# A change to a kernel

A Trainium2 kernel in raw Bass. Each change is traced through the code before it is run; then its result is given, and at the end why.

## The inputs

From the reference program:

~~~python
kernel_name = 'mk_prb_d1_jaxref_r8_1df775'
_drawn_inputs = setup_inputs
def setup_inputs(seed: int=0):
    np.random.seed(seed)
    _w = jnp.asarray
    def _L0_attn_setup():
        import jax, jax.numpy as jnp
        import numpy as np
        B, T, D, H = (4, 256, 128, 16)
        HD = D // H
        EPS = 1e-05
        NEG = 10000000000.0
        key = jax.random.key(seed)
        k1, k2, k3 = jax.random.split(key, 3)
        return {'target': jax.random.normal(k1, (B, T, D), dtype=jnp.float32), 'w_qkv': jax.random.normal(k2, (D, 3 * D), dtype=jnp.float32) * 0.02, 'w_proj': jax.random.normal(k3, (D, D), dtype=jnp.float32) * (0.02 / np.sqrt(24.0)), 'b_proj': jnp.zeros((D,), dtype=jnp.float32), 'ln_gamma': jnp.ones((D,), dtype=jnp.float32), 'ln_beta': jnp.zeros((D,), dtype=jnp.float32)}
    _L0_attn_in = _L0_attn_setup()
    def _L0_ffn_setup():
        import jax, jax.numpy as jnp
        import numpy as np
        E, D, MULT, K = (8, 128, 4, 2)
        B, S = (4, 256)
        H = MULT * D
        key = jax.random.key(seed)
        k0, k1, k2, k3 = jax.random.split(key, 4)
        x = jax.random.normal(k0, (B, S, D), dtype=jnp.float32)
        Wr = jax.random.normal(k1, (E, D), dtype=jnp.float32) * D ** (-0.5)
        W1 = jax.random.normal(k2, (E, D, H), dtype=jnp.float32) * D ** (-0.5)
        b1 = jnp.zeros((E, H), dtype=jnp.float32)
        W2 = jax.random.normal(k3, (E, H, D), dtype=jnp.float32) * H ** (-0.5)
        b2 = jnp.zeros((E, D), dtype=jnp.float32)
        return {'x': x, 'Wr': Wr, 'W1': W1, 'b1': b1, 'W2': W2, 'b2': b2}
    _L0_ffn_in = _L0_ffn_setup()
    _d = {'L0_attn_target': _L0_attn_in['target'], 'L0_attn_w_qkv': _L0_attn_in['w_qkv'], 'L0_attn_w_proj': _L0_attn_in['w_proj'], 'L0_attn_b_proj': _L0_attn_in['b_proj'], 'L0_attn_ln_gamma': _L0_attn_in['ln_gamma'], 'L0_attn_ln_beta': _L0_attn_in['ln_beta'], 'L0_ffn_Wr': _L0_ffn_in['Wr'], 'L0_ffn_W1': _L0_ffn_in['W1'], 'L0_ffn_b1': _L0_ffn_in['b1'], 'L0_ffn_W2': _L0_ffn_in['W2'], 'L0_ffn_b2': _L0_ffn_in['b2']}
    _x0 = _d['L0_attn_target']
    _d['L0_attn_target'] = jax.random.normal(jax.random.fold_in(jax.random.key(seed), 1), (32, 256, 128), dtype=_x0.dtype)
    del _x0
    return _d
def setup_inputs(seed=0):
    import zlib
    import numpy as np
    out = dict(_drawn_inputs(seed))
    spreads = {'L0_attn_b_proj': (0.0, 0.1),
     'L0_attn_ln_gamma': (1.0, 0.2),
     'L0_attn_ln_beta': (0.0, 0.1),
     'L0_ffn_b1': (0.0, 0.544),
     'L0_ffn_b2': (0.0, 0.371)}
    factors = {'L0_attn_w_qkv': 8.0, 'L0_attn_w_proj': 8.0}
    for name, (base, spread) in spreads.items():
        noise = np.random.default_rng([zlib.crc32(name.encode()), seed]).standard_normal(out[name].shape)
        drawn = base * np.exp(spread * noise) if base else spread * noise
        out[name] = jnp.asarray(drawn.astype(out[name].dtype))
    for name, factor in factors.items():
        out[name] = (out[name] * factor).astype(out[name].dtype)
    return out
~~~

## The kernel

This version passes the check below. Parts that the changes do not touch are left out, as marked.

~~~python
from contextlib import ExitStack
import concourse.bass as bass
from concourse import mybir
F32 = mybir.dt.float32
F16 = mybir.dt.float16
BF16 = mybir.dt.bfloat16
I32 = mybir.dt.int32
U32 = mybir.dt.uint32
ALU = mybir.AluOpType
ACT = mybir.ActivationFunctionType
AX = mybir.AxisListType
P = 128
def attention_and_moe(nc, x, w_qkv, w_proj, b_proj, gamma, beta, w_router, w1, b1, w2, b2, out):
    B, T, D = x.shape
# ... lines 15 to 17 left out
    QT = T // P
    NT = B * QT
# ... lines 20 to 28 left out
    NS = B * T * 2 // S + E
# ... lines 30 to 33 left out
    assert D == P and QT == 2 and HD == 8 and G * J == H and ROWS == 4 * HD
    ctx = ExitStack()
    with ctx:
        def sb(name, shape, dt=F32):
            return ctx.enter_context(nc.sbuf_tensor(name, shape, dt))
        def sem(name):
            return ctx.enter_context(nc.semaphore(name))
        qk_rows = nc.dram_tensor("qk_rows", [2, 2, P, 4, T], F16).ap()
        parts_dram = nc.dram_tensor("parts_dram", [2 * B * T + NS * S, D], F32).ap()
        x_slots = nc.dram_tensor("x_slots", [NS * S, SW], F32).ap()
        x_all = sb("x_all", [P, NT, D])
        xn_rows = sb("xn_rows", [P, NT, SW])
        xn_all = xn_rows[:, :, 0:D]
        xnT16 = sb("xnT16", [P, B, 2, T], F16)
# ... lines 48 to 73 left out
        v_aug = sb("v_aug", [P, 2, QT, H, 32])
        shift = sb("shift", [P, QT, J, G])
# ... lines 76 to 79 left out
        o_n = sb("o_n", [P, QT, H, HD])
        o_nT = sb("o_nT", [P, T])
        xpb = sb("xpb", [P, QT, D])
        x2 = sb("x2", [P, QT, D])
        st2 = sb("st2", [P, QT, 6])
        mv2 = sb("mv2", [P, QT, 2])
        rstd2 = sb("rstd2", [P, QT])
        y2 = sb("y2", [P, QT, D])
        PIECES = E
        piece = (pieces_f32[:, 0, :], pieces_f32[:, 1, :])
# ... lines 90 to 129 left out
        hT_parts = probs[:, 2:4, :].bitcast(F16).rearrange("p b (w c s) -> p b w c s", w=2, s=S)
        Y_BUFS, DEST_BUFS = 4, 8
        y = o_T[:, :, :].rearrange("p b (t d) -> p b t d", d=D)
        spare_row = sb("spare_row", [P, NS * 2])
        dest = sb("dest", [P, DEST_BUFS, 2], I32)
        chosen = sb("chosen", [P, DEST_BUFS, 2, 2])
        LAST_CHUNKS, PART_BUFS = 8, 4
        LC = NT // LAST_CHUNKS
        parts = xn_rows[:, :, :].rearrange("p t d -> p (t d)")[:, 0:NT * D].rearrange("p (b t d) -> p b t d", b=PART_BUFS, d=2 * D)
        wide = [ctx.enter_context(nc.psum_tensor(f"wide{i}", [P, 1024], F32)) for i in range(2)]
        logits = wide[0][:, 0:NT * E].rearrange("p (t e) -> p t e", e=E)
        bank = {n: ctx.enter_context(nc.psum_tensor(f"bank_{n}", [P, 512], F32)) for n in ("maxA", "maxB", "head", "misc")}
        x_loaded = [sem(f"x_loaded{c}") for c in range(2 * CHUNKS)]
        weights_loaded = sem("weights_loaded")
        consts = sem("consts")
        prep = sem("prep")
        var_ready = sem("var_ready")
        rstd_ready = sem("rstd_ready")
        moments_ready = sem("moments_ready")
        normed_act = sem("normed_act")
        normed_dve = sem("normed_dve")
        xnT_filled = sem("xnT_filled")
        x_high = sem("x_high")
        x_low = sem("x_low")
        w_high = sem("w_high")
        w_low = sem("w_low")
        wrT_filled = sem("wrT_filled")
        wr_high = sem("wr_high")
        wr_low = sem("wr_low")
        logits_filled = sem("logits_filled")
        filled = {n: sem(f"filled_{n}") for n in ("wide0", "wide1", "maxA", "maxB", "head", "misc")}
        emptied = {n: sem(f"emptied_{n}") for n in filled}
        piece_loaded = [sem(f"piece_loaded{u}") for u in range(2)]
        piece_high = sem("piece_high")
        piece_low = sem("piece_low")
        qk_hi_ready = sem("qk_hi_ready")
        qk_high_ready = sem("qk_high_ready")
        rows_stored = sem("rows_stored")
        half_loaded = [sem(f"half_loaded{h}") for h in range(2)]
        shift_loaded = sem("shift_loaded")
        probs_ready = sem("probs_ready")
        rden_ready = sem("rden_ready")
        xpb_ready = sem("xpb_ready")
        st2_ready = sem("st2_ready")
# ... lines 174 to 180 stand in the diff
        fill_ready = sem("fill_ready")
        slots_filled = sem("slots_filled")
        less_top = sem("less_top")
        exp_router = sem("exp_router")
        route = sem("route")
        route_counts = sem("route_counts")
        packing = sem("packing")
        choosing = sem("choosing")
        sent = [sem(f"sent{u}") for u in range(2)]
        xg_loaded = [sem(f"xg_loaded{u}") for u in range(4)]
        xg_T_filled = sem("xg_T_filled")
        xg_T_high = sem("xg_T_high")
        xg_T_ready = sem("xg_T_ready")
        h_filled = sem("h_filled")
        h_ready = sem("h_ready")
        h_high = sem("h_high")
        h_high_2 = sem("h_high_2")
        h_parts_ready = sem("h_parts_ready")
        y_filled = sem("y_filled")
        b2_ready = sem("b2_ready")
        xg_used = sem("xg_used")
        y_ready = sem("y_ready")
        placed = [sem(f"placed{u}") for u in range(DEST_BUFS)]
        parts_loaded = [sem(f"parts_loaded{u}") for u in range(PART_BUFS)]
        parts_added = sem("parts_added")
        out_ready = sem("out_ready")
        out_stored = sem("out_stored")
        PROJECT, MAXIMA, SOFT, FINISH, LAST = range(5)
        SEND = SOFT
        STAGES = 5
        USES = [
            ("maxA", "m0", MAXIMA), ("maxB", "m1", MAXIMA), ("misc", "qk", PROJECT),
            ("head", "o1", FINISH), ("maxA", "m2", MAXIMA), ("maxB", "m3", MAXIMA),
            ("misc", "v", MAXIMA), ("maxA", "m4", MAXIMA), ("wide0", "s0", SOFT),
            ("maxB", "m5", MAXIMA), ("wide1", "s1", SOFT), ("misc", "oT0", FINISH),
            ("maxA", "m6", MAXIMA), ("maxB", "m7", MAXIMA), ("wide0", "s2", SOFT),
            ("misc", "oT1", FINISH), ("maxA", "m8", MAXIMA), ("maxB", "m9", MAXIMA),
            ("head", "onT", FINISH), ("wide1", "s3", SOFT), ("maxA", "m10", MAXIMA),
            ("wide0", "s4", SOFT), ("maxB", "m11", MAXIMA), ("head", "o0", SOFT),
            ("misc", "shift", MAXIMA), ("wide1", "s5", SOFT), ("head", "proj", FINISH),
        ]
        LAST_AFTER, SUM_AFTER, SEND_AFTER = "shift", "s0", ("m0", "s2")
        TAIL = 24
        assert (TAIL - STAGES + 1) % 2 == 0
        SCORES = [(0, (0,)), (0, (1,)), (1, (0, 1)), (0, (2,)), (0, (3,)), (1, (2, 3))]
        def has(s, stage):
            return 0 <= s - stage < B if isinstance(s, int) else True
        def use(s, what):
            name = next(n for n, w, _ in USES if w == what)
            mine = [(w, h) for n, w, h in USES if n == name]
            at = [w for w, h in mine if has(s, h)].index(what)
            per_stage = [(h, sum(x == h for _, x in mine)) for h in range(STAGES)]
            if isinstance(s, int):
                return name, at + sum(n * min(max(s - h, 0), B) for h, n in per_stage)
            return name, s * len(mine) + (at - sum(n * h for h, n in per_stage))
# ... lines 236 to 249 left out
        def later(eng, sem_, count, when):
            if when:
                eng.wait_ge(sem_, count)
        def beyond(s, n):
            return s > n if isinstance(s, int) else True
        def steps(eng, step, after=((), ()), first_tile=None, written_out=False):
# ... lines 256 to 266 left out
            for s in range(first_whole + count, B + STAGES - 1):
                if s == B + 2 and first_tile:
# ... lines 269 to 271 left out
        def experts_of(eng, i):
            return eng.value_load(packed_i[0:1, 0, bass.ds(i, 1)], min_val=0, max_val=(1 << FIELDS * BITS) - 1)
# ... lines 274 to 289 left out
        def pieces(s):
            if not isinstance(s, int):
                return ()
            return [i for i in range(PIECES) if s == TAIL + i + (i == PIECES - 1)]
# ... lines 294 to 301 left out
        def part_of(i, low):
            w, at = 2 * (2 * i // PIECES) + low, 2 * HID * (i % (PIECES // 2))
            return w_parts[:, w, at:at + 2 * HID]
# ... lines 305 to 309 left out
        BETA_PARTS = 8
# ... lines 311 to 328 left out
        def _(sp):
            xt = x.rearrange("b (t p) d -> p (b t) d", p=P)
            for c in range(2 * CHUNKS):
                cols = slice(c * TC // 2, (c + 1) * TC // 2)
                sp.dma_start(x_all[:, cols, :], xt[:, cols, :]).then_inc(x_loaded[c], 16)
            def load_piece(i):
                w = w1[2 * i:2 * i + 2].rearrange("e p h -> p e h") if i < PIECES // 2 else \
                    w2[2 * i - PIECES:2 * i + 2 - PIECES].rearrange("e (c p) d -> p (e c) d", p=P)
                sp.dma_start(piece[i % 2].rearrange("p (a b) -> p a b", b=w.shape[2]), w).then_inc(piece_loaded[i % 2], 16)
# ... lines 338 to 355 left out
            def step(s, par):
                for i in pieces(s):
# ... lines 358 to 360 left out
                if has(s, MAXIMA):
                    b = s - MAXIMA
                    if has(s - 1, SOFT):
# ... lines 364 to 370 left out
                if has(s, PROJECT):
# ... lines 372 to 377 left out
                    if has(s, SOFT):
# ... lines 379 to 383 left out
                if has(s, MAXIMA):
# ... lines 385 to 397 left out
            def tile(s, k, experts):
# ... lines 399 to 401 left out
                later(sp, xg_used, s * 2 - 6, beyond(s, 3))
                sp.nop(nofuse=True)
                sp.dma_start(xg[:, quad, :, :], x_slots[bass.ds(s * S, S), :].rearrange("(t p) d -> p t d", p=P)).then_inc(xg_loaded[quad], 16)
# ... lines 405 to 407 left out
            both = parts_dram[0:2 * B * T, :].rearrange("(t p c) d -> p t (c d)", p=P, c=2)
# ... lines 409 to 413 left out
        def _(pool):
# ... lines 415 to 446 left out
            pool.iota(spare_row[:, :], pattern=[[P, NS * 2]], base=2 * B * T, channel_multiplier=1,
                      allow_small_or_imprecise_dtypes=True).then_inc(consts, 1)
            pool.memset(fill[:, :, :], 0.0).then_inc(consts, 1)
            pool.wait_ge(consts, 24)
            pool.memset(fill[:, :, D + 1], NOWHERE).then_inc(fill_ready, 1)
            pool.memset(q_diag[:, 0, :, :, :], 0.0).then_inc(consts, 1)
            for c, (begin, end) in enumerate(MOMENTS):
                pool.wait_ge(var_ready, c + 1)
                pool.tensor_tensor(rstd[:, begin:end], var[:, begin:end], half[:, 0:end - begin], ALU.pow).then_inc(rstd_ready, 1)
                if c == 1:
                    pool.wait_ge(w_high, 1)
                    pool.tensor_tensor(w16[:, 1, :], wqkv[:, :], w16[:, 0, :], ALU.subtract).then_inc(w_low, 1)
                    pool.memset(q_diag[:, 1, :, :, :], 0.0).then_inc(consts, 1)
                elif c == 2:
                    pool.memset(v_aug[:, :, :, :, :], 0.0).then_inc(consts, 1)
                    pool.wait_ge(consts, 27)
                    pool.memset(v_aug[:, :, :, :, HD:HD + 1], 1.0).then_inc(consts, 1)
            for c in range(BETA_PARTS):
                tiles_ = slice(NT // BETA_PARTS * c, NT // BETA_PARTS * (c + 1))
                wait_normed(pool, 2 * c + 1)
                pool.tensor_tensor(x_all[:, tiles_, :], x_all[:, tiles_, :],
                                   beta_bc[:, :].rearrange("p (o d) -> p o d", o=1).to_broadcast([P, NT // BETA_PARTS, D]), ALU.add).then_inc(offset_ready, 1)
            def send_tile(t):
                for c in range(2):
                    pool.indirect_dma_start(out=x_slots, out_offset=bass.IndirectOffsetOnAxis(ap=slot_i[:, t, c:c + 1], axis=0),
                                            in_=xn_rows[:, t, :], in_offset=None).then_inc(sent[t % 2], 16)
            def mask(s, u):
                made(pool, s, f"s{u}")
                pool.nop(nofuse=True)
                n, width = (J, T) if SCORES[u][0] == 0 else (2 * J, P)
                part = probs[:, u, :].rearrange("p (j q) -> p j q", q=width)[:, :, 0:P]
                pool.affine_select(out=part, in_=part, compare_op=ALU.is_ge, fill=0.0, base=0,
                                   pattern=[[0, n], [1, P]], channel_multiplier=-1).then_inc(probs_ready, 1)
            def sums(s):
                b = s - FINISH
                if has(s - 1, FINISH):
                    made(pool, s - 1, "proj")
                pool.tensor_tensor(xpb[:, :, :], xn_all[:, bass.ds(b * QT, QT), :],
                                   bproj_bc[:, :].rearrange("p (o d) -> p o d", o=1).to_broadcast([P, QT, D]), ALU.add).then_inc(xpb_ready, 1)
            def step(s, par):
                if isinstance(s, int) and s == SEND:
                    pool.wait_ge(slots_filled, 256)
                    pool.wait_ge(route, ROUTE_DONE)
                for _, what, stage_ in USES:
                    if what[0] == "s" and what != "shift" and has(s, SOFT):
                        mask(s, int(what[1:]))
                    for t in sends(s, what):
# ... lines 494 to 504 stand in the diff
                    pool.tensor_tensor(rstd2[:, :], mv2[:, :, 1], half[:, 0:QT], ALU.pow).then_inc(rstd2_ready, 1)
            steps(pool, step, written_out=True)
            def tile(s, k, experts):
                if second(s):
                    of = (k - 2) % DEST_BUFS
                    pool.wait_ge(y_ready, s * 2 - 2)
                    pool.nop(nofuse=True)
                    for t in range(2):
                        pool.indirect_dma_start(out=parts_dram, out_offset=bass.IndirectOffsetOnAxis(ap=dest[:, of, t:t + 1].bitcast(U32), axis=0),
                                                in_=y[:, of % Y_BUFS, t, :], in_offset=None).then_inc(placed[of], 16)
            tiles(pool, tile, load=False)
        @block.scalar
        def _(act):
            act.dma_start(wqkv[:, :], w_qkv).then_inc(weights_loaded, 16)
            act.dma_start(wp[:, :], w_proj).then_inc(weights_loaded, 16)
            act.dma_start(wr[:, :], w_router).then_inc(weights_loaded, 16)
            act.dma_start(bproj_bc[:, :], b_proj.rearrange("(o d) -> o d", o=1).to_broadcast([P, D])).then_inc(weights_loaded, 16)
            act.dma_start(gamma_bc[:, :], gamma.rearrange("(o d) -> o d", o=1).to_broadcast([P, D])).then_inc(weights_loaded, 16)
            act.dma_start(beta_bc[:, :], beta.rearrange("(o d) -> o d", o=1).to_broadcast([P, D])).then_inc(weights_loaded, 16)
            act.wait_ge(weights_loaded, 96)
            act.activation(w16[:, 0, :], wqkv[:, :], ACT.Copy).then_inc(w_high, 1)
            act.wait_ge(wrT_filled, 1)
            act.activation(wr16[:, 0, :], bank["head"][:, 0:E], ACT.Copy, scale=ROUTER_SCALE).then_inc(wr_high, 1)
            def high_group(g):
                act.wait_ge(xnT_filled, g + 1)
                act.activation(part_of_group(g, 0), transposed(g)[:, :].rearrange("p (b q) -> p b q", b=2), ACT.Copy).then_inc(x_high, 1)
            def exp_of_logits():
                act.wait_ge(less_top, 2)
                act.activation(prob[:, :, :], prob[:, :, :], ACT.Exp, scale=1.0 / ROUTER_SCALE).then_inc(exp_router, 1)
                act.activation(top[:, 1, :], top[:, 1, :], ACT.Exp, scale=1.0 / ROUTER_SCALE).then_inc(exp_router, 1)
            def copy(s, what, dst, cols, rows=P, scale=1.0):
                ps, empty = full(act, s, what)
                act.activation(dst, ps[0:rows, 0:cols], ACT.Copy, scale=scale).then_inc(empty, 1)
            def exp(s, u):
                ps, empty = full(act, s, f"s{u}")
                act.activation(probs[:, u, :], ps[:, :], ACT.Exp, scale=SCALE).then_inc(empty, 1)
            def step(s, par):
                for _, what, stage_ in USES:
                    if not has(s, stage_):
                        pass
                    elif what == "qk":
                        ps, _ = full(act, s, what)
                        later(act, rows_stored, s * 16, beyond(s, 0))
                        act.activation(split[:, 0:5:4, :], ps[:, :].rearrange("p (c q) -> p c q", c=2), ACT.Copy).then_inc(qk_hi_ready, 1)
                    elif what == "v":
                        ps, empty = full(act, s, what)
                        act.activation(v_aug[:, 1 - par, :, :, 0:HD],
                                       ps[:, 0:QT * D].rearrange("p (t h d) -> p t h d", t=QT, h=H), ACT.Copy).then_inc(empty, 1)
                    elif what in ("o0", "o1"):
                        ps, empty = full(act, s, what)
                        half_ = int(what[1:])
                        act.activation(o_T[:, 2 * half_:2 * half_ + 2, :], ps[:, :], ACT.Copy).then_inc(empty, 1)
                    elif what == "onT":
                        copy(s, what, o_nT[:, :], T)
                    elif what == "shift":
# ... lines 560 to 574 stand in the diff
                    act.activation(hT[:, par, c, :], wide[par][:, S * c:S * (c + 1)], ACT.Gelu,
                                   bias=b1_all[:, bass.ds(e, 1), c:c + 1].rearrange("p a b -> p (a b)")).then_inc(h_ready, 1)
            def high_hidden(s, par, half_):
                cs = slice(HC // 2 * half_, HC // 2 * (half_ + 1))
                act.wait_ge(h_ready, s * HC + HC // 2 * (half_ + 1))
                act.activation(hT_parts[:, par, 0, cs, :], hT[:, par, cs, :], ACT.Copy).then_inc(h_high, 1)
            def tile(s, k, experts):
                quad = k % 4
                par = quad % 2
                if hides(s):
                    hidden(s - 1, 1 - par, expert_of(experts, k, 1), 0)
                if first(s):
                    act.wait_ge(xg_T_filled, s + 1)
                    act.activation(xgT[:, par, 0, :], bank[("maxA", "misc")[par]][:, 0:S], ACT.Copy).then_inc(xg_T_high, 1)
                if hides(s):
                    high_hidden(s - 1, 1 - par, 0)
                    hidden(s - 1, 1 - par, expert_of(experts, k, 1), 1)
                if second(s):
                    of = (k - 2) % DEST_BUFS
                    before = (k - 2 - Y_BUFS) % DEST_BUFS
                    later(act, placed[before], (s - k) * 4 + (32 if k >= 2 + Y_BUFS else 0), beyond(s, 1 + Y_BUFS))
                    act.wait_ge(xg_used, s * 2 - 2)
                    act.wait_ge(y_filled, s - 1)
                    for t in range(2):
                        act.activation(y[:, of % Y_BUFS, t, :], bank[("head", "maxB")[par]][:, D * t:D * (t + 1)], ACT.Copy,
                                       scale=chosen[:, of, t, 0:1]).then_inc(y_ready, 1)
            def first_tile():
                act.wait_ge(expert_weights, 32)
                act.wait_ge(packing, EXPERTS_PACKED)
                experts = experts_of(act, 0)
                tile(0, 0, experts)
                return experts
            for g in range(GROUPS):
                if g < ACT_GROUPS:
                    if 4 * g in [begin for begin, _ in MOMENTS]:
                        act.wait_ge(moments_ready, [begin for begin, _ in MOMENTS].index(4 * g) + 1)
                    for t in range(4 * g, 4 * g + 4):
                        ins = act.activation(xn_all[:, t, :], x_all[:, t, :], ACT.Identity, bias=offset[:, t:t + 1], scale=rstd[:, t:t + 1])
                    ins.then_inc(normed_act, 1)
                if g > 0:
                    high_group(g - 1)
                if g == EARLY_AFTER:
                    step(0, 0)
            high_group(GROUPS - 1)
            experts = steps(act, step, after=((), (exp_of_logits,)), first_tile=first_tile)
            tiles(act, tile, experts=experts, begun=1)
            for c in range(LAST_CHUNKS):
                act.wait_ge(out_ready, c + 1)
                act.dma_start(out.rearrange("b (t p) d -> p (b t) d", p=P)[:, LC * c:LC * (c + 1), :],
                              x_all[:, LC * c:LC * (c + 1), :]).then_inc(out_stored, 16)
            act.wait_ge(out_stored, 16 * LAST_CHUNKS)
        @block.vector
        def _(dve):
# ... lines 628 to 631 left out
            V.tensor_scalar(split[:, 7, :], split[:, 7, :], is_edge[:, :], SHIFT_UNIT, ALU.add, ALU.mult).then_inc(prep, 1)
            def normalise_group(g):
                for t in range(4 * g, 4 * g + 4):
                    ins = V.tensor_scalar(xn_all[:, t, :], x_all[:, t, :], mean[:, t:t + 1], rstd[:, t:t + 1], ALU.subtract, ALU.mult)
# ... lines 636 to 640 left out
            def low_router():
                dve.wait_ge(wr_high, 1)
                V.scalar_tensor_tensor(out=wr16[:, 1, :], in0=bank["head"][:, 0:E], scalar=ROUTER_SCALE, in1=wr16[:, 0, :],
                                       op0=ALU.mult, op1=ALU.subtract).then_inc(wr_low, 1)
            def tiles_moments(begin, end):
                for t in range(begin, end):
                    if t % 8 == 0:
                        dve.wait_ge(x_loaded[t // 8], 16)
                    V.bn_stats(stats[:, t, :], x_all[:, t, :]).then_inc(prep, 1)
            prep_count = 2
            def moments(c):
# ... lines 652 to 658 left out
                V.tensor_tensor(var[:, cols], se, so, ALU.add).then_inc(prep, 1)
                V.tensor_tensor(mean[:, cols], me, mo, ALU.add).then_inc(prep, 1)
                dve.wait_ge(prep, prep_count + 1)
                V.tensor_tensor(dev[:, cols], dev[:, cols], dev[:, cols], ALU.mult).then_inc(prep, 1)
                dve.wait_ge(prep, prep_count + 4)
                V.scalar_tensor_tensor(out=var[:, cols], in0=dev[:, cols], scalar=D / 4.0, in1=var[:, cols],
                                       op0=ALU.mult, op1=ALU.add).then_inc(prep, 1)
                dve.wait_ge(prep, prep_count + 5)
                V.scalar_tensor_tensor(out=var[:, cols], in0=var[:, cols], scalar=1.0 / D, in1=eps[:, 0:end - begin],
                                       op0=ALU.mult, op1=ALU.add).then_inc(var_ready, 1)
                prep_count += 5
            def offsets(c):
                cols = slice(*MOMENTS[c])
                dve.wait_ge(rstd_ready, c + 1)
                V.scalar_tensor_tensor(out=offset[:, cols], in0=mean[:, cols], scalar=-0.5, in1=rstd[:, cols],
                                       op0=ALU.mult, op1=ALU.mult).then_inc(moments_ready, 1)
# ... lines 675 to 684 left out
            def picks():
# ... lines 686 to 688 left out
                for c in range(2):
# ... lines 690 to 692 left out
                    then(V.tensor_tensor(key16[:, :, :], is_top16[:, :, :], over_tiles(order16[:, :], NT), ALU.mult))
                    then(V.tensor_reduce(best[:, c, :], key16[:, :, :], axis=AX.X, op=ALU.max))
                    then(V.tensor_tensor(pick16[:, c, :, :], over_tiles(order16[:, :], NT), over_experts(best[:, c, :]), ALU.is_equal))
                    if c == 0:
                        then(V.scalar_tensor_tensor(out=others[:, :, :].rearrange("p t e -> p (t e)"),
                                                    in0=pick16[:, 0, :, :].rearrange("p t e -> p (t e)"), scalar=-FAR,
                                                    in1=wide[0][:, 0:NT * E], op0=ALU.mult, op1=ALU.add))
                assert route_count == ROUTE_PICKED + 1, route_count
            def places():
# ... lines 702 to 704 left out
                then(V.tensor_scalar(xn_rows[:, :, D + 4], best[:, 0, :], -1.0, float(E), ALU.mult, ALU.add))
                dve.wait_ge(route_counts, 1)
                total = wide[1][:, 512:1024]
                then(V.tensor_reduce(padded[:, :], total.rearrange("p (t e) -> p e t", e=E), axis=AX.X, op=ALU.add))
                then(V.tensor_scalar(padded_i[:, :], padded[:, :], float(S - 1), None, ALU.add))
                then(V.tensor_scalar(padded_i[:, :], padded_i[:, :], S.bit_length() - 1, None, ALU.logical_shift_right))
                then(V.tensor_scalar(padded[:, :], padded_i[:, :], float(S), None, ALU.mult))
                then(V.tensor_tensor_scan(ends[:, :], ones[:, 0:E], padded[:, :], 0.0, ALU.mult, ALU.add))
                then(V.tensor_tensor(padded[:, :], ends[:, :], padded[:, :], ALU.subtract))
                for e in range(E):
                    V.tensor_tensor_scan(place[:, :, e], ones[:, :], total.rearrange("p (t e) -> p t e", e=E)[:, :, e],
                                         padded[:, e:e + 1], ALU.mult, ALU.add).then_inc(route, 1)
                    route_count += 1
                dve.wait_ge(exp_router, 2)
                then(V.tensor_reduce(red[:, :], prob[:, :, :], axis=AX.X, op=ALU.add))
                then(V.tensor_tensor(rank[:, :, :], wide[1][:, 0:512].rearrange("p (t e) -> p t e", e=E), place[:, :, :], ALU.add))
                for c in range(2):
                    V.tensor_tensor((others, place)[c][:, :, :], pick16[:, c, :, :], rank[:, :, :], ALU.mult).then_inc(route, 1)
                    route_count += 1
                then(V.reciprocal(xn_rows[:, :, D], red[:, :]))
                then(V.tensor_tensor(red[:, :], top[:, 1, :], xn_rows[:, :, D], ALU.mult))
                then(V.tensor_tensor(xn_rows[:, :, D + 2], red[:, :], xn_rows[:, :, D], ALU.subtract))
                for c in range(2):
                    V.tensor_reduce(slot[:, c, :], (others, place)[c][:, :, :], axis=AX.X, op=ALU.add).then_inc(route, 1)
# ... lines 729 to 737 left out
                ins.then_inc(packing, 1)
                dve.wait_ge(packing, packing_count)
            def pack_experts():
                dve.wait_ge(slots_filled, 256)
                then_pack(V.tensor_tensor(past[:, :, :], tile_start[:, :].rearrange("p (t o) -> p t o", o=1).to_broadcast([P, NS, E]),
                                     over_tiles(ends[:, :], NS), ALU.is_ge))
                then_pack(V.tensor_reduce(expert[:, :], past[:, :, :], axis=AX.X, op=ALU.add))
                then_pack(V.tensor_scalar(padded_experts[:, 2:2 + NS], expert[:, :], float(E - 1), None, ALU.min))
                for j in range(FIELDS):
                    u, place = divmod(j, FIELDS // 2)
                    field = padded_experts[:, j:j + UNROLL * (RUNS - 1) + 1:UNROLL]
                    if place == 0:
                        then_pack(V.tensor_copy(packed[:, u, :], field))
                    else:
                        then_pack(V.scalar_tensor_tensor(out=packed[:, u, :], in0=field, scalar=float(1 << BITS * place), in1=packed[:, u, :],
                                                    op0=ALU.mult, op1=ALU.add))
                then_pack(V.tensor_copy(packed_i[:, :, :], packed[:, :, :]))
                then_pack(V.tensor_scalar(packed_i[:, 1, :], packed_i[:, 1, :], BITS * FIELDS // 2, None, ALU.logical_shift_left))
                then_pack(V.tensor_tensor(packed_i[:, 0, :], packed_i[:, 0, :], packed_i[:, 1, :], ALU.bitwise_or))
                assert packing_count == EXPERTS_PACKED, packing_count
            FAR = 1e38
            def maximum(s, m):
                ps, empty = full(dve, s, f"m{m}")
                g, u = divmod(m, 3)
                if u == 0:
                    dst, nh = shift[:, 0, :, g], 4
                else:
                    dst, nh = shift[:, 1, 2 * (u - 1):2 * u, g], 2
                V.tensor_reduce(dst, ps[:, :].rearrange("p (j k) -> p j k", j=nh), axis=AX.X, op=ALU.max,
                                negate=True).then_inc(empty, 1)
            def normalise(s, t):
                ps, empty = full(dve, s, f"oT{t}")
                heads = ps[:, :].rearrange("p (h r) -> p h r", r=ROWS)
                V.reciprocal(rden[:, :], heads[:, :, HD]).then_inc(rden_ready, 1)
                dve.wait_ge(rden_ready, (s - FINISH) * 2 + (t + 1))
                V.tensor_tensor(o_n[:, t, :, :], heads[:, :, 0:HD],
                                rden[:, :].rearrange("p (h o) -> p h o", o=1).to_broadcast([P, H, HD]), ALU.mult).then_inc(empty, 1)
            def low_parts(s):
                ps, empty = full(dve, s, "qk")
                dve.wait_ge(qk_hi_ready, s + 1)
                V.tensor_tensor(split[:, 2:6:3, :], ps[:, :].rearrange("p (c q) -> p c q", c=2),
                                split[:, 0:5:4, :], ALU.subtract).then_inc(empty, 1)
                V.tensor_copy(split[:, 1:7:5, :], split[:, 0:5:4, :]).then_inc(qk_high_ready, 1)
            def add_and_measure(s):
# ... lines 782 to 789 stand in the diff
                    V.bn_stats(st2[:, t, :], x2[:, t, :]).then_inc(st2_ready, 1)
                dve.wait_ge(st2_ready, b * 2 + 2)
                dve.nop(nofuse=True)
                for t in range(QT):
                    V.bn_aggr(mv2[:, t, :], st2[:, t, :]).then_inc(mv2_ready, 1)
                dve.wait_ge(mv2_ready, b * 3 + 2)
# ... lines 796 to 805 stand in the diff
                        pass
                    elif what[0] == "m":
                        maximum(s, int(what[1:]))
                    elif what == "qk":
                        low_parts(s)
                    elif what[:2] == "oT":
                        normalise(s, int(what[2:]))
                        if what == "oT1" and isinstance(s, int) and s == B + 1:
                            split_b2()
                    elif what == "proj":
                        for i in pieces(s - 1) if isinstance(s, int) else ():
                            low_piece(i)
                        add_and_measure(s)
                    if what == LAST_AFTER and has(s, LAST):
                        last(s)
                if isinstance(s, int) and s == FINISH:
                    pack_experts()
            def low_piece(i):
                dve.wait_ge(piece_high, i + 1)
                V.tensor_tensor(part_of(i, 1), piece[i % 2], part_of(i, 0), ALU.subtract).then_inc(piece_low, 1)
            def split_b2():
                dve.wait_ge(rows_stored, 16 * B)
                dve.wait_ge(expert_weights, 32)
                V.memset(b2_parts[:, :, :], 0.0).then_inc(b2_ready, 1)
                V.tensor_copy(b2_high[0:2, :, :], b2_twice[:, :, :]).then_inc(b2_ready, 1)
                dve.wait_ge(b2_ready, 2)
                V.scalar_tensor_tensor(out=b2_parts[0:2, :, :], in0=b2_high[0:2, :, :], scalar=minus_row[:, :], in1=b2_twice[:, :, :],
                                       op0=ALU.mult, op1=ALU.add).then_inc(b2_ready, 1)
            def low_hidden(s, par, half_):
                cs = slice(HC // 2 * half_, HC // 2 * (half_ + 1))
                if half_ == 0:
                    dve.wait_ge(h_high, s + 1)
                else:
                    dve.wait_ge(h_ready, s * HC + HC)
                    V.tensor_copy(hT_parts[:, par, 0, cs, :], hT[:, par, cs, :]).then_inc(h_high_2, 1)
                    dve.wait_ge(h_high_2, s + 1)
                V.tensor_tensor(hT_parts[:, par, 1, cs, :], hT[:, par, cs, :], hT_parts[:, par, 0, cs, :],
                                ALU.subtract).then_inc(h_parts_ready, 1)
            def tile(s, k, experts):
                quad = k % 4
                par = quad % 2
                if first(s):
                    dve.wait_ge(xg_loaded[quad], (s - quad) * 4 + 16)
                    V.scalar_tensor_tensor(out=chosen[:, k, :, :], in0=xg[:, quad, :, D + 4:D + 5].to_broadcast([P, 2, 2]),
                                           scalar=padded_experts[:, bass.ds(s + 2, 1)], in1=xg[:, quad, :, D + 2:D + 4],
                                           op0=ALU.not_equal, op1=ALU.mult).then_inc(choosing, 1)
                    dve.wait_ge(choosing, s + 1)
                    V.tensor_tensor(chosen[:, k, :, :], chosen[:, k, :, :], xg[:, quad, :, D:D + 2], ALU.add).then_inc(xg_used, 1)
                    dve.wait_ge(xg_T_high, s + 1)
                    V.tensor_tensor(xgT[:, par, 1, :], bank[("maxA", "misc")[par]][:, 0:S], xgT[:, par, 0, :], ALU.subtract).then_inc(xg_T_ready, 1)
                    later(dve, placed[k], (s - k) * 4, beyond(s, DEST_BUFS - 1))
                    dve.wait_ge(xg_used, s * 2 + 1)
                    V.tensor_tensor(dest[:, k, :], chosen[:, k, :, 1], spare_row[:, bass.ds(s * 2, 2)], ALU.min).then_inc(xg_used, 1)
                if hides(s):
                    low_hidden(s - 1, 1 - par, 0)
                    low_hidden(s - 1, 1 - par, 1)
            tiles_moments(0, 8)
            moments(0)
            tiles_moments(8, 12)
            low_router()
            offsets(0)
            tiles_moments(12, 16)
            moments(1)
            tiles_moments(16, 24)
            offsets(1)
            tiles_moments(24, 32)
            moments(2)
            low_group(0)
            tiles_moments(32, 40)
            offsets(2)
            low_group(1)
            tiles_moments(40, 48)
            moments(3)
            low_group(2)
            tiles_moments(48, 56)
            offsets(3)
            low_group(3)
            step(0, 0)
            tiles_moments(56, 64)
            moments(4)
            low_group(4)
            dve.wait_ge(rstd_ready, 5)
            cols = slice(*MOMENTS[4])
            V.tensor_scalar(mean[:, cols], mean[:, cols], 0.5, None, ALU.mult).then_inc(prep, 1)
            prep_count += 1
            dve.wait_ge(prep, prep_count)
            for g in range(ACT_GROUPS, GROUPS):
                normalise_group(g)
                low_group(g - ACT_GROUPS + 5)
# ... lines 895 to 903 stand in the diff
                dve.wait_ge(parts_loaded[c % PART_BUFS], 16 * (c // PART_BUFS + 1))
                V.tensor_tensor(mine[:, :, 0:D], mine[:, :, 0:D], mine[:, :, D:2 * D], ALU.add).then_inc(parts_added, 1)
                dve.wait_ge(parts_added, c + 1)
                V.tensor_tensor(here, here, mine[:, :, 0:D], ALU.add).then_inc(out_ready, 1)
        @block.tensor
        def _(pe):
            M = nc.tensor.matmul
            pe.wait_ge(weights_loaded, 96)
            pe.wait_ge(consts, 23)
            nc.tensor.transpose(bank["head"][:, 0:E], wr[:, :], ident[0:E, 0:E]).then_inc(wrT_filled, 1)
            PRODUCTS = ((0, 0), (0, 1), (1, 0))
            def router(g):
                pe.wait_ge(x_low, g + 1)
                for t in range(4 * g, 4 * g + 4):
                    for n_, (xp, wp_) in enumerate(PRODUCTS):
                        last = M(logits[:, t, :], xnT16[:, t // 2, xp, P * (t % 2):P * (t % 2 + 1)], wr16[:, wp_, :],
                                 start=(n_ == 0), stop=(n_ == 2), skip_group_check=True)
                if g == GROUPS - 1:
                    last.then_inc(logits_filled, 1)
            def count_picks():
                pe.wait_ge(route, ROUTE_PICKED + 1)
                for n_, counting in enumerate((after16, ones16)):
                    for c in range(2):
                        last = M(wide[1][:, 512 * n_:512 * (n_ + 1)], counting[:, :], pick16[:, c, :, :].rearrange("p t e -> p (t e)"),
                                 start=(c == 0), stop=(c == 1))
                last.then_inc(route_counts, 1)
            def step(s, par):
                b = s - SOFT
                def scores(u):
                    ps, fill_ = room(pe, s, f"s{u}")
                    kt, gs = SCORES[u]
                    keys = k_cat[:, par, :, P * kt:P * (kt + 1)]
                    if kt == 0:
                        for h2 in range(2):
                            last = M(ps[:, 512 * h2:512 * (h2 + 1)], keys[:, gs[0], :],
                                     q_diag[:, par, gs[0], 2 * h2:2 * h2 + 2, :], start=True, stop=True)
                    else:
                        for n_, g in enumerate(gs):
                            last = M(ps[:, 512 * n_:512 * (n_ + 1)], keys[:, g, :],
                                     q_diag[:, par, g, :, P:T], start=True, stop=True)
                    last.then_inc(fill_, 1)
                def maxima(m):
                    ps, fill_ = room(pe, s, f"m{m}")
                    g, u = divmod(m, 3)
                    qt, js, keys = (0, range(J), P) if u == 0 else (1, (2 * u - 2, 2 * u - 1), T)
# ... lines 949 to 955 left out
                def values(half_, of, count):
# ... lines 957 to 959 left out
                    for n_ in range(2):
                        g = 2 * half_ + n_
                        for kt in range(QT):
# ... lines 963 to 971 left out
                def project_qk():
                    ps, fill_ = room(pe, s, "qk")
                    for c in range(2):
                        for n_, (wp_, xp) in enumerate(PRODUCTS):
                            last = M(ps[:, T * c:T * (c + 1)], w16[:, wp_, D * c:D * (c + 1)],
                                     xnT16[:, bass.ds(s, 1), xp, :].rearrange("p a q -> p (a q)"), start=(n_ == 0), stop=(n_ == 2))
                    last.then_inc(fill_, 1)
                def project_v():
                    ps, fill_ = room(pe, s, "v")
                    for t in range(QT):
                        for n_, (xp, wp_) in enumerate(PRODUCTS):
                            last = M(ps[:, D * t:D * (t + 1)], xnT16[:, bass.ds(s - 1, 1), xp, P * t:P * (t + 1)].rearrange("p a q -> p (a q)"),
# ... lines 984 to 992 left out
                def transpose_shifts():
# ... lines 994 to 996 left out
                    for t in range(QT):
# ... lines 998 to 1000 left out
                def transpose_normed():
                    made(pe, s, "oT1")
                    ps, fill_ = room(pe, s, "onT")
                    for t in range(QT):
                        last = nc.tensor.transpose(ps[:, P * t:P * (t + 1)], o_n[:, t, :, :].rearrange("p h d -> p (h d)"), ident[:, :])
                    last.then_inc(fill_, 1)
                def project_out():
                    made(pe, s, "onT")
                    ps, fill_ = room(pe, s, "proj")
                    for t in range(QT):
                        last = M(ps[:, D * t:D * (t + 1)], o_nT[:, P * t:P * (t + 1)], wp[:, :], start=True, stop=True)
                    last.then_inc(fill_, 1)
                for _, what, stage_ in USES:
                    if not has(s, stage_):
# ... lines 1015 to 1035 left out
            def all_emptied(names):
                for name in names:
                    pe.wait_ge(emptied[name], B * sum(n == name for n, _, _ in USES))
            def tile(s, k, experts):
# ... lines 1040 to 1042 left out
                if first(s):
                    pe.wait_ge(xg_loaded[quad], (s - quad) * 4 + 16)
                    later(pe, xg_T_ready, s - 1, beyond(s, 1))
# ... lines 1046 to 1048 left out
                if second(s):
                    later(pe, y_ready, s * 2 - 6, beyond(s, 3))
                    results = bank[("head", "maxB")[par]]
                    for t in range(2):
                        M(results[:, D * t:D * (t + 1)], one_rows[:, :], b2_parts[:, bass.ds(e_2, 1), :].rearrange("p a d -> p (a d)"),
                          start=(t == 0), stop=False, skip_group_check=True)
                    for c in range(HC):
                        if c % 2 == 0:
                            pe.wait_ge(h_parts_ready, s * 2 + (c // 2 - 3))
                        for t in range(2):
                            for n_, (hp, wp_) in enumerate(PRODUCTS):
                                last = M(results[:, D * t:D * (t + 1)], hT_parts[:, par, hp, c, P * t:P * (t + 1)],
                                         w2_parts[:, wp_, bass.ds(e_2, 1), c, :].rearrange("p a d -> p (a d)"),
                                         start=False, stop=(c == HC - 1 and n_ == 2), skip_group_check=True)
                    last.then_inc(y_filled, 1)
                if first(s):
                    pe.wait_ge(xg_T_ready, s + 1)
                    for c in range(HC):
                        for n_, (wp_, xp) in enumerate(PRODUCTS):
                            last = M(wide[par][:, S * c:S * (c + 1)], w1_parts[:, wp_, bass.ds(e_1, 1), P * c:P * (c + 1)].rearrange("p a d -> p (a d)"),
# ... lines 1069 to 1118 left out
~~~

## The check

Each version is built for the chip and then run in the instruction-level simulator with its race detector on. The run must end, and the outputs must be finite and agree with the reference within bounds. A version can fail by a data race, a semaphore race, a deadlock, NaN or inf, wrong values, a read of memory that it has not written, or a refusal by the build. The simulator fills memory that was never written with NaN and refuses most reads of bytes that still belong to an earlier tile.

## Change 1, to the kernel above

~~~diff
--- before.py
+++ after.py
@@ -174,7 +174,6 @@
         mv2_ready = sem("mv2_ready")
         rstd2_ready = sem("rstd2_ready")
         y2_ready = sem("y2_ready")
-        y2_scaled = sem("y2_scaled")
         offset_ready = sem("offset_ready")
         res_ready = sem("res_ready")
         expert_weights = sem("expert_weights")
@@ -494,11 +493,6 @@
                         send_tile(t)
                     if what == SUM_AFTER and has(s, FINISH):
                         sums(s)
-                if has(s, LAST):
-                    b = s - LAST
-                    pool.wait_ge(y2_scaled, b * QT + QT)
-                    mine = x_all[:, b * QT:(b + 1) * QT, :]
-                    pool.tensor_tensor(mine, mine, y2[:, :, :], ALU.add).then_inc(res_ready, 1)
                 if has(s, FINISH):
                     b = s - FINISH
                     pool.wait_ge(mv2_ready, b * 3 + 3)
@@ -560,15 +554,6 @@
                         copy(s, what, shift_T[:, :], T, rows=H, scale=1.0 / SHIFT_UNIT)
                     elif what[0] == "s":
                         exp(s, int(what[1:]))
-                if has(s, LAST):
-                    b = s - LAST
-                    act.wait_ge(rstd2_ready, b * 1 + 1)
-                    act.wait_ge(y2_ready, b * QT + QT)
-                    for t in range(QT):
-                        act.activation(y2[:, t, :], y2[:, t, :], ACT.Copy, scale=rstd2[:, t:t + 1]).then_inc(y2_scaled, 1)
-                for i in pieces(s):
-                    act.wait_ge(piece_loaded[i % 2], 16 * (i // 2 + 1))
-                    act.activation(part_of(i, 0), piece[i % 2], ACT.Copy).then_inc(piece_high, 1)
             def hidden(s, par, e, half_):
                 act.wait_ge(h_filled, s * 2 + (half_ + 1))
                 for c in range(HC // 2 * half_, HC // 2 * (half_ + 1)):
@@ -782,8 +767,6 @@
                 b = s - FINISH
                 ps, empty = full(dve, s, "proj")
                 dve.wait_ge(xpb_ready, b * 1 + 1)
-                if has(s, LAST):
-                    dve.wait_ge(y2_ready, (s - LAST) * QT + QT)
                 V.tensor_tensor(x2[:, :, :], ps[:, 0:QT * D].rearrange("p (t d) -> p t d", t=QT), xpb[:, :, :], ALU.add).then_inc(empty, 1)
                 made(dve, s, "proj")
                 for t in range(QT):
@@ -796,10 +779,15 @@
                 V.tensor_scalar(mv2[:, :, 1], mv2[:, :, 1], LN_EPS, None, ALU.add).then_inc(mv2_ready, 1)
             def last(s):
                 b = s - LAST
-                later(dve, res_ready, b * 1, beyond(s, LAST))
                 for t in range(QT):
                     V.scalar_tensor_tensor(out=y2[:, t, :], in0=x2[:, t, :], scalar=mv2[:, t, 0:1], in1=gamma_bc[:, :],
                                            op0=ALU.subtract, op1=ALU.mult).then_inc(y2_ready, 1)
+                dve.wait_ge(rstd2_ready, b * 1 + 1)
+                for t in range(QT):
+                    dve.wait_ge(y2_ready, b * 2 + (t + 1))
+                    mine = x_all[:, bass.ds(b * QT + t, 1), :].rearrange("p a d -> p (a d)")
+                    V.scalar_tensor_tensor(out=mine, in0=y2[:, t, :], scalar=rstd2[:, t:t + 1], in1=mine,
+                                           op0=ALU.mult, op1=ALU.add).then_inc(res_ready, 1)
             def step(s, par):
                 for _, what, stage_ in USES:
                     if not has(s, stage_):
@@ -895,9 +883,9 @@
             for g in range(GROUPS - ACT_GROUPS + 5, GROUPS):
                 low_group(g)
             picks()
+            dve.wait_ge(offset_ready, BETA_PARTS)
             steps(dve, step, after=((), (places,)), first_tile=lambda: tile(0, 0, None))
             tiles(dve, tile, load=False, begun=1)
-            dve.wait_ge(res_ready, B)
             for c in range(LAST_CHUNKS):
                 mine = parts[:, c % PART_BUFS, :, :]
                 here = x_all[:, LC * c:LC * (c + 1), :]
~~~

### Trace

1. The hunks, in order.
- Hunk 1 removes the semaphore `y2_scaled`.
- Hunk 2 removes the GpSimd LAST block: the wait on `y2_scaled`, the add of `y2` into `x_all`, the increment of `res_ready`.
- Hunk 3 removes two blocks from the ScalarE `step`: the LAST block (waits on `rstd2_ready`, `y2_ready`; scaling of `y2`; `y2_scaled`) and the loop `for i in pieces(s)` (wait on `piece_loaded`, copy of `piece[i % 2]` into `part_of(i, 0)`, increment of `piece_high`).
- Hunk 4 removes the VectorE wait on `y2_ready` in `add_and_measure` (`x2`, `mv2`).
- Hunk 5 removes the wait on `res_ready` in `last` and adds waits on `rstd2_ready` and `y2_ready` and two `scalar_tensor_tensor` ops on `x_all`, `y2`, `rstd2`, which increment `res_ready`.
- Hunk 6 adds `dve.wait_ge(offset_ready, BETA_PARTS)` and removes `dve.wait_ge(res_ready, B)`.

2. Sizes. `x_loaded` waits at `t // 8` and `tiles_moments` runs to 64, so NT = 64; with QT = 2, B = 32. E = 8, so PIECES = 8. STAGES = 5, FINISH = 3, LAST = 4, TAIL = 24. Steps run to `B + STAGES - 1` = 36, that is s = 0..35.

3. Hunk 1. Are uses of `y2_scaled` left? The printed uses are the ScalarE increment and the GpSimd wait, and both go in hunks 2 and 3. The name leaves cleanly in the printed lines.

4. Hunk 3, second block. Who increments `piece_high` after the change? The removed line was `act.activation(part_of(i, 0), piece[i % 2], ACT.Copy).then_inc(piece_high, 1)`. The ScalarE block is printed in full from line 517 to its end, with lines 560 to 571 in the diff, and it now holds no mention of `piece_high`, `piece_loaded` or `part_of`. The added lines of the diff increment only `res_ready`. In the passing version that line gave 8 increments, one per piece, matching the waits i + 1 = 1..8, so it was the producer those waits count.

5. The waiter stays. In the VectorE `step`: `elif what == "proj": for i in pieces(s - 1) if isinstance(s, int) else (): low_piece(i)`, and `low_piece` opens with `dve.wait_ge(piece_high, i + 1)`. `pieces(s)` returns i where `s == TAIL + i + (i == PIECES - 1)`: i = 0 at s = 24, i = 3 at s = 27, i = 6 at s = 30, i = 7 at s = 32. VectorE uses `pieces(s - 1)`: piece 0 in step 25, piece 3 in step 28, piece 7 in step 33. The use "proj" has stage FINISH; `has(25, FINISH)` tests 0 <= 22 < 32 and holds.

6. Is step 25 run with an integer s? The body of `steps`, lines 256 to 266, is left out. The printed `for s in range(first_whole + count, B + STAGES - 1)` writes the tail out with integers, and `pieces` returns nothing for a non-integer s, so the passing version can only split the expert weights if steps 24 to 33 are integers. Hence step 25 emits `wait_ge(piece_high, 1)`. The semaphore stays at 0, and VectorE stops there, ahead of `add_and_measure(25)` for b = 22.

7. What follows from the stop. "proj" is the last entry of USES, so VectorE has done the rest of step 25. Bank "head" is not emptied for proj of step 25, `mv2_ready` stays at 22 * 3 = 66, and GpSimd's `pool.wait_ge(mv2_ready, b * 3 + 3)` for b = 22 needs 69 and blocks. TensorE's next use of "head" and the maxima of step 26 depend on VectorE. `out_ready` is never raised, so ScalarE cannot pass `act.wait_ge(out_ready, c + 1)`. The run cannot end. No reader reaches `part_of(i, 0)` in `low_piece`, since the subtraction sits behind the blocked wait. What remains is whether something fails in steps 0 to 25 first.

8. Hunk 5, counts. `last` runs after "shift" when `has(s, LAST)`. s = 4, b = 0: two ops raise `y2_ready` to 2; waits are `rstd2_ready` >= 1, then `y2_ready` >= 1 and >= 2. s = 14, b = 10: `rstd2_ready` >= 11, `y2_ready` >= 21, 22. s = 25, b = 21: 22, then 43, 44. The last, s = 35, b = 31, would need 32, 63, 64. `rstd2_ready` for b comes from GpSimd at the end of its step b + 3, after `mv2_ready` >= 3b + 3 from `add_and_measure(b + 3)`, which precedes `last(b + 4)` on VectorE. The GpSimd masks of step b + 3 need ScalarE exps of that step, which do not depend on `last(b + 4)`. No cycle forms here. The read of `y2[:, t, :]` follows its write through `y2_ready`.

9. Operands of the new op. `in0`, `in1`, `out` and the pointer scalar `rstd2[:, t:t + 1]` are fp32 SBUF starting at partition 0. The Trainium skill (VectorE: DVE Perf Modes) says the build refuses such an op when the start partitions of its SBUF inputs differ; here all are 0. `mine` has shape [128, 128], tile index b * 2 + t, at most 63. With a non-integer s the index is a `bass.ds` register offset on VectorE; the code that turns it into registers is the builder's and is not printed.

10. `rstd2` overwrite. GpSimd writes `rstd2` for b + 1 after `mv2_ready` >= 3(b + 1) + 3, incremented by VectorE ops of `add_and_measure(b + 4)`, issued after `last(b + 4)`. Between lie the waits `made(dve, s, "proj")`, `st2_ready` and `mv2_ready` on later VectorE ops. The Trainium skill (PSUM — Partial Sum Buffer) states the VectorE queue is strict FIFO, and that an increment attached to an engine instruction fires on completion. The chain through `mv2_ready` orders the write after the read.

11. Hunk 4. `last(s)` reads `x2` and `mv2[:, t, 0:1]`; `add_and_measure(s)` then overwrites both. The removed wait was `y2_ready` >= 2b + 2. The new `last` already waits `y2_ready` >= b * 2 + 2 at t = 1, earlier in the same stream, so the removed wait is covered with the same value: 2 at b = 0, 44 at b = 21.

12. Removed `later(dve, res_ready, ...)`. `y2` is overwritten in `last(s + 1)` while the readers from `last(s)` are now VectorE ops. No wait names `res_ready` any more. Between them stand waits on semaphores raised by later VectorE ops, for instance `dve.wait_ge(st2_ready, b * 2 + 2)` in `add_and_measure(s)`. With in-order execution on that queue the readers are done by then; a detector report here is possible only if it ignores that order.

13. Hunk 6. `x_all` gets beta added by GpSimd in 8 parts, each raising `offset_ready`; `dve.wait_ge(offset_ready, BETA_PARTS)` waits for 8 before `steps`, so the new read-modify-write of `x_all` follows all of them. The adds wait on `wait_normed`, whose body is left out; the normalisation it names precedes this wait on VectorE, and on ScalarE needs `moments_ready`, `rstd` and earlier groups. The earlier ScalarE reads of `x_all` are behind those same normed waits. The dropped `res_ready` >= B wait lies past the stop of step 6 and is never reached.

14. Weighing. The missing producer of `piece_high` is certain on every schedule: VectorE blocks in step 25 on a semaphore that no printed line increments. A race report on `y2` or `rstd2` in steps 4 to 25 would come earlier but is only possible, and steps 10 to 12 close it through later waits. The forecast is a run that hangs at `dve.wait_ge(piece_high, 1)`.

Verdict before the run: it deadlocks (chance of passing: 2 in 100).

### Result

The version deadlocked.

~~~text
DeadlockException: Deadlock detected!
simulate(): machine quiescent with 18 timeline(s) still parked — deadlock:
  core 0 I-1586: parked on SemWait { wait: SyncWait { sync_type: semaphore, id: 151, ant_name: Some("mv2_ready"), wait_mode: sem_ge_imm, wait_value: Some(69), wait_reg: None }, receive_overhead_ns: 35 }
  core 0 I-2365: parked on SemWait { wait: SyncWait { sync_type: semaphore, id: 129, ant_name: Some("filled_head"), wait_mode: sem_ge_imm, wait_value: Some(94), wait_reg: None }, receive_overhead_ns: 8 }
  core 0 I-337: parked on SemWait { wait: SyncWait { sync_type: semaphore, id: 140, ant_name: Some("piece_low"), wait_mode: sem_ge_imm, wait_value: Some(1), wait_reg: None }, receive_overhead_ns: 0 }
[cut]
~~~

## Trying a fix

Step 4 found it. `mv2_ready` 69 is GpSimd's 22 * 3 + 3; `filled_head` 94 fits "o1" of step 26, likely through left-out `full`; `piece_low` 1 is the first `low_piece` result. The message is cut. The ScalarE `pieces(s)` loop must return.

~~~diff
--- before.py
+++ after.py
@@ -555,4 +555,7 @@
                     elif what[0] == "s":
                         exp(s, int(what[1:]))
+                for i in pieces(s):
+                    act.wait_ge(piece_loaded[i % 2], 16 * (i // 2 + 1))
+                    act.activation(part_of(i, 0), piece[i % 2], ACT.Copy).then_inc(piece_high, 1)
             def hidden(s, par, e, half_):
                 act.wait_ge(h_filled, s * 2 + (half_ + 1))
~~~

The loop again gives `piece_high` its eight increments, each one ScalarE step ahead of the matching `low_piece`, so step 25 passes. The `LAST` work stays on VectorE. Two risks remain: ScalarE no longer waits on `rstd2_ready` and `y2_ready`, which may have ordered a left-out access, and the final adds read `x_all` with no wait on `res_ready`. Later VectorE waits, such as those on `choosing`, cover the latter, so a pass is likely. Chance of passing: 88 in 100.

The patched version passed the check.

The run confirms that restoring the loop removes the deadlock and that no further fault shows in the simulator; the patched version was not run on a chip. The patch cures the fault and gives up nothing the change set out to do: the `LAST` work stays on VectorE. The guesses at `full` and at a left-out access that the ScalarE waits ordered were not tested alone. The printed lines show no second place to mend.

## Why change 1 failed

The deciding rule comes from the code: a semaphore wait needs a producer. Before the change, the ScalarE loop beside the `LAST` block supplied one increment of `piece_high` per piece, a step ahead of the VectorE wait. A chip would hang too (not run): the Trainium skill, Debugging Trainium Hangs, lists unsatisfiable semaphore waits as a cause of hangs.

The trace in hindsight. Step 4 decided the case, and steps 5 to 7 placed the stop. Step 6 rested on the left-out body of `steps` and step 13 on the left-out `wait_normed`; the result bears out the first, and no hang arose from the second. The race doubts of steps 10 and 12 on `rstd2` and `y2` are settled for the simulator: the patched version keeps those lines unchanged and passed. The place of the dropped `res_ready` wait of step 13, never reached in the failing run, was reached in the patched one, and no race was reported.

To carry over. When a change deletes a block from one engine's stream, list every `then_inc` inside the deleted lines, neighbouring loops included, and check that the increments that remain still bring each semaphore to the count that each remaining wait on it needs.
